# A change to a kernel

A Trainium2 kernel in raw Bass. Each change is traced through the code before it is run; then its result is given, and at the end why.

## The inputs

From the reference program:

~~~python
kernel_name = 'mk_xattn_ffn_d1_seqx_r8_b5b2c8'
~~~

The reference program's inputs, by name, type and shape:

~~~text
x: float32 [8, 128, 512]
ctx_4096: float32 [8, 128, 512]
pos_BxS2: int32 [8, 128]
mask_BxSxS2_ik0: int32 [8, 128, 128]
L0_xattn_Wq: float32 [512, 4096]
L0_xattn_Wk: float32 [512, 1024]
L0_xattn_Wv: float32 [512, 1024]
L0_xattn_Wo: float32 [4096, 512]
L0_ffn_router_weight: float32 [64, 512]
L0_ffn_router_bias: float32 [64]
L0_ffn_expert_bias: float32 [64, 512]
~~~

## The kernel

This version passes the check below. Parts that the changes do not touch are left out, as marked.

~~~python
from contextlib import ExitStack
import numpy as np
import concourse.bass as bass
from concourse import mybir
F32 = mybir.dt.float32
F32R = mybir.dt.float32r
BF16 = mybir.dt.bfloat16
I32 = mybir.dt.int32
ALU = mybir.AluOpType
ACT = mybir.ActivationFunctionType
X_AXIS = mybir.AxisListType.X
B, S, E = 8, 128, 512
KV, GH, D = 8, 4, 128
NX, TOP = 64, 8
MAX_POS, THETA = 512, 10000.0
EPS = 1e-5
SCALE = float(D) ** -0.5
MASKED = -(2.0**100)
P = 128
W = 512
# ... lines 21 to 26 stand in the diff
STEPS = KV * B
FIRST = 2
PAIR = 2
HALVES = 2
A11, A12, S2, S3, S1, S4, A22 = range(7)
B11, B21, T3, B22, T1, T2, T4 = range(7)
PIECES = 4
W0, W3, W1, W2 = range(PIECES)
U_V = 0
U_K = U_V + KB * B
KK = KV * NH
# ... lines 38 to 42 left out
KEYS = [(g, half) for g in range(KV) for half in range(NH)]
RA, RB = 2, 4
B_O = KB * C
FF = 2
# ... lines 47 to 49 left out
def xattn_ffn(nc, x, ctx, pos, mask, rope, wq, wk, wv, wo, router, router_bias, expert_bias, out):
    v_dram = nc.dram_tensor("v_dram", (KV * NH * P, HB * D), F32, kind="Internal").ap()
    k_dram = nc.dram_tensor("k_dram", (KV * P, T), F32, kind="Internal").ap()
    with ExitStack() as stack:
        kib = 1024
        base = -(-nc.sbuf_base // 32) * 32
        def at(name, cols, dt, offset, parts=P):
            return nc.alloc_sbuf_tensor_at(name, [parts] + cols, dt, offset=base + int(offset * kib))
        def bank(name):
            return stack.enter_context(nc.psum_tensor(name, [P, W], F32))
        def sem(name):
            return stack.enter_context(nc.semaphore(name))
        x_hi = at("x_hi", [7, HALVES, W], F32R, 0)
        x_lo = at("x_lo", [7, HALVES, W], F32R, 28)
        x_raw = at("x_raw", [7, HALVES, W], F32, 28)
        resid = at("resid", [B, E], F32, 56)
        cosT = at("cosT", [T], F32, 72)
        sinT = at("sinT", [T], F32, 76)
        mask_bias = at("mask_bias", [B, S], BF16, 80)
# ... lines 69 to 71 left out
        w_sum = at("w_sum", [4, HALVES * P], F32, 98)
# ... lines 73 to 76 left out
        ebias = at("ebias", [E], F32, 110)
# ... lines 78 to 81 left out
        mask_in = at("mask_in", [B, S], I32, 52)
        ff_y = at("ff_y", [FF, E], F32, 0)
        ff_eb_hi = at("ff_eb_hi", [E], F32R, 4)
        ff_eb_lo = at("ff_eb_lo", [E], F32R, 6)
        ff_xT = at("ff_xT", [E], F32, 8)
        ff_out = at("ff_out", [2, E], F32, 10)
        ff_logit = at("ff_logit", [NX], F32, 14)
        ff_exp = at("ff_exp", [FF, NX], F32, 14.25)
        ff_rest = at("ff_rest", [FF, NX], F32, 14.75)
        ff_kept = at("ff_kept", [NX], F32, 15.25)
        ff_split = at("ff_split", [2, NX], F32R, 15.5)
        ff_splitT = at("ff_splitT", [S], F32R, 16)
        ff_colsum = at("ff_colsum", [NX], F32, 16.5)
        ff_shift = at("ff_shift", [2, NX], F32, 16.75)
        ff_rsum = at("ff_rsum", [FF], F32, 17.25)
# ... lines 97 to 102 stand in the diff
        wk_hi = [at(f"wk{r}_hi", [C, D], F32R, o) for r, o in enumerate(wk_at)]
        wk_lo = [at(f"wk{r}_lo", [C, D], F32R, o + 2) for r, o in enumerate(wk_at)]
        qT = at("qT", [NH, GH, W], F32, 112)
        w_hi = [at("w0_hi", [7, HALVES, P], F32R, 128), at("w1_hi", [7, HALVES, P], F32R, 176)]
        w_lo = [at("w0_lo", [7, HALVES, P], F32R, 135), at("w1_lo", [7, HALVES, P], F32R, 183)]
        routerT = at("routerT", [C, NX], F32, 142)
        rbias = at("rbias", [NX], F32, 143)
        ones = at("ones", [P], F32, 143.25)
        ctxT_hi = at("ctxT_hi", [C, T], F32R, 144)
        ctxT_lo = at("ctxT_lo", [C, T], F32R, 160)
        wo_hi = at("wo_hi", [GH, E], F32R, 144)
        wo_lo = at("wo_lo", [GH, E], F32R, 152)
        oT_hi = at("oT_hi", [W], F32R, 160)
        oT_lo = at("oT_lo", [W], F32R, 162)
        probs = at("probs", [2, GH, S], F32, 164)
# ... lines 118 to 125 left out
        x_norm = at("x_norm", [2, E], F32, 194)
        rot = at("rot", [2, W], F32, 202)
        rot_key = at("rot_key", [W], F32, 110)
        ident = at("ident", [P], F32, 206)
# ... lines 130 to 142 left out
        ff_mv = at("ff_mv", [2], F32, 207.09375)
        ff_var = at("ff_var", [1], F32, 207.125)
# ... lines 145 to 147 left out
        ff_sum = at("ff_sum", [FF], F32, 207.25)
# ... lines 149 to 154 left out
        probT = bank("probT")
        attnT = bank("attnT")
        outp0, bank_c = bank("outp0"), bank("bank_c")
        early_banks = [bank_a, bank_b, outp0, bank_c]
        cycle_banks = [(bank_a, bank_b, bank_c), (outp0, probT, attnT)]
        table_bank = [score[0], score[1], probT, attnT]
        mixes = [bank_b] * (B - 4) + [score[0], bank_b, score[1], attnT]
        logit_bank = [bank_a] * (B - 1) + [probT]
        x_bank = [probT, attnT]
# ... lines 164 to 203 left out
        sin_done = sem("sin_done")
        rope_done = sem("rope_done")
        k_hi = sem("k_hi")
        k_lo = sem("k_lo")
        w_summed = sem("w_summed")
        a_hi = sem("a_hi")
        a_lo = sem("a_lo")
# ... lines 211 to 216 stand in the diff
        m4_done = sem("m4_done")
        m5_done = sem("m5_done")
        m6_done = sem("m6_done")
        m7_done = sem("m7_done")
        s_done = sem("s_done")
        t_done = sem("t_done")
        u_done = sem("u_done")
# ... lines 224 to 234 left out
        pt_lo = sem("pt_lo")
# ... lines 236 to 238 left out
        ot_hi = sem("ot_hi")
        ot_lo = sem("ot_lo")
        o_done = sem("o_done")
        acc_done = sem("acc_done")
        f_stats = sem("f_stats")
        f_mv = sem("f_mv")
        f_var = sem("f_var")
        f_rstd = sem("f_rstd")
        f_mr = sem("f_mr")
# ... lines 248 to 252 left out
        f_xT = sem("f_xT")
        f_xTs = sem("f_xTs")
        f_raw = sem("f_raw")
        f_logit = sem("f_logit")
        f_max = sem("f_max")
        f_exp = sem("f_exp")
# ... lines 259 to 261 left out
        f_kept = sem("f_kept")
        f_khi = sem("f_khi")
        f_klo = sem("f_klo")
        f_ksum = sem("f_ksum")
        f_weight = sem("f_weight")
        f_scale = sem("f_scale")
        f_bias = sem("f_bias")
        f_y = sem("f_y")
        f_keptT = sem("f_keptT")
        f_keptTs = sem("f_keptTs")
        f_mix = sem("f_mix")
        f_out = sem("f_out")
# ... lines 274 to 304 left out
        def _(sp):
# ... lines 306 to 325 left out
            def load_ctx(half, c):
                cols = slice(half * W, (half + 1) * W)
# ... lines 328 to 332 left out
            def store_v(i):
                half, b = i // B, i % B
                sp.wait_ge(proj_free, U_V + i + 1)
                sp.dma_start(v_tiles[b // HB, b % HB, :, half * GH:(half + 1) * GH, :],
                             heads(v_stage[:, i % VS, :])).then_inc(dma_vout[i % VS], 16)
            def store_k(k):
                g, half = KEYS[k]
                i = k - NH
                sp.wait_ge(rope_done, k + 1)
                sp.dma_start(k_dram[g * P:(g + 1) * P, half * W:(half + 1) * W], k_stage[:, key_slot(i), :]).then_inc(
                    dma_kout[key_slot(i)], 16)
            def load_v(g, half):
                sp.dma_start(v_raw[:, half, :], v_dram[bass.ds(g * (NH * P) + half * P, P), :]).then_inc(dma_v[half], 16)
            def load_k(g, half):
                cols = slice(half * W, (half + 1) * W)
                sp.dma_start(kT[:, cols], k_dram[bass.ds(g * P, P), cols]).then_inc(dma_k[half], 16)
# ... lines 349 to 354 left out
            for i in range(RB, KB * C):
                sp.wait_ge(b_lo, i - RB + 1)
# ... lines 357 to 360 left out
            sp.dma_start(mask_in[:, :, :], mask).then_inc(dma_mask, 16)
            for i in range(KB * B):
# ... lines 363 to 365 left out
                if i == 6:
                    sp.wait_ge(b_lo, KB * C)
                    load_pair(0, 0)
                if 9 <= i < 9 + KV - RA:
                    load_wk(RA + i - 9)
            sp.dma_start(routerT[:, :, :], router).then_inc(dma_router, 16)
            sp.dma_start(rbias[:, :], router_bias.unsqueeze(0).broadcast_to([P, NX])).then_inc(dma_ffn, 16)
            sp.wait_ge(x_ps, B)
            for h in range(2):
                load_wo(0, h)
            for k in range(NH, KK):
# ... lines 377 to 379 left out
                if k == 10:
                    sp.wait_ge(a_lo, PIECES * PAIR)
                    for h in range(2, GH):
                        load_wo(0, h)
                if k == 11:
                    for i in range(VS):
                        sp.wait_ge(dma_vout[i], 16 * len(range(i, KB * B, VS)))
# ... lines 387 to 390 left out
            sp.dma_start(ebias[0:NX, :], expert_bias).then_inc(dma_ffn, 16)
            sp.dma_start(ebias[NX:2 * NX, :], expert_bias).then_inc(dma_ffn, 16)
            def stream(g, pairs):
                for h in range(GH):
                    load_wo(g + 1, h)
                sp.wait_ge(qk_done, HB + g * B)
                load_k(g + 1, 0)
                sp.wait_ge(pv_done, HB + g * B)
# ... lines 399 to 401 left out
                sp.wait_ge(qk_done, B + g * B)
                load_k(g + 1, 1)
                if pairs > 1:
                    load_pair(6, g)
                sp.wait_ge(pv_done, B + g * B)
                load_v(g + 1, 1)
            with sp.Fori(0, KV - 3) as g:
# ... lines 409 to 419 stand in the diff
                k0, g, per = k
                pool.wait_ge(rot_done, k0 + 1 + g * per)
                pool.tensor_tensor(rot_of(k0), rot_of(k0), sinT[:, half * W:(half + 1) * W],
                                   ALU.mult).then_inc(sin_done, 1)
            def lo_b(dst, hi, slot, count):
                pool.wait_ge(b_hi, count)
                pool.tensor_tensor(dst, ring_b[:, slot, :], hi.bitcast(F32), ALU.subtract).then_inc(b_lo, 1)
# ... lines 427 to 430 left out
            def sums12(p, g):
# ... lines 432 to 436 left out
                sum_w(S1, pair[:, 1, 0:2 * P], pair[:, 1, 2 * P:], ALU.add, p, g)
                sum_w(S2, w_sum[:, S1 - S2, :], pair[:, 0, 0:2 * P], ALU.subtract, p, g, after=1)
            def sum3(p, g):
                pair = pair_of(p)
                sum_w(S3, pair[:, 0, 0:2 * P], pair[:, 1, 0:2 * P], ALU.subtract, p, g)
            def sum4(p, g):
                sum_w(S4, pair_of(p)[:, 0, 2 * P:], w_sum[:, 0, :], ALU.subtract, p, g, after=2)
            def lo_w(piece, p, g):
# ... lines 445 to 448 left out
                elif piece == W3:
                    dst, src, top = lo[:, A22], halves(pair_of(p)[:, 1, 2 * P:]), hi[:, A22]
# ... lines 451 to 457 left out
                pool.tensor_tensor(dst, src, top.bitcast(F32), ALU.subtract).then_inc(a_lo, 1)
            pool.memset(ident[:, :], 0.0).then_inc(ident_done, 1)
            pool.memset(power[:, :], -0.5).then_inc(power_done, 1)
            pool.wait_ge(ident_done, 1)
            pool.affine_select(out=ident[:, :], in_=ident[:, :], compare_op=ALU.not_equal, fill=1.0, base=0,
                               pattern=[[-1, P]], channel_multiplier=1).then_inc(ident_done, 1)
# ... lines 464 to 479 left out
            def sum_x(q):
                cols = slice(q * 2 * S, (q + 1) * 2 * S)
                pool.wait_ge(x_copied, (q + 1) * HB)
                pool.tensor_tensor(x_raw[:, T1, :, cols], x_raw[:, T3, :, cols], x_raw[:, B11, :, cols], ALU.subtract).then_inc(x_summed, 1)
                pool.wait_ge(x_summed, 4 * q + 1)
                pool.tensor_tensor(x_raw[:, T3, :, cols], x_raw[:, B22, :, cols], x_raw[:, T3, :, cols], ALU.subtract).then_inc(x_summed, 1)
                pool.tensor_tensor(x_raw[:, T2, :, cols], x_raw[:, B22, :, cols], x_raw[:, T1, :, cols], ALU.subtract).then_inc(x_summed, 1)
                pool.wait_ge(x_summed, 4 * q + 3)
                pool.tensor_tensor(x_raw[:, T4, :, cols], x_raw[:, B21, :, cols], x_raw[:, T2, :, cols], ALU.subtract).then_inc(x_summed, 1)
# ... lines 489 to 543 left out
            def step(g, b, first=False, lead=True, last=False):
# ... lines 545 to 583 left out
                if last and b == 1:
                    pool.wait_ge(f_ebhi, 1)
                    pool.tensor_tensor(ff_eb_lo[:, :], ebias[:, :], ff_eb_hi[:, :].bitcast(F32), ALU.subtract).then_inc(f_eblo, 1)
# ... lines 587 to 597 left out
            def ffn_rstd(b):
                pool.wait_ge(f_var, b + 1)
                if b >= 2:
                    pool.wait_ge(f_bias, b - 1)
                pool.tensor_tensor(ff_rstd[:, b % 2:b % 2 + 1], ff_var[:, :], power[:, 0:1], ALU.pow).then_inc(f_rstd, 1)
                pool.wait_ge(f_rstd, b + 1)
                pool.tensor_tensor(ff_mr[:, b % 2:b % 2 + 1], ff_mv[:, 0:1], ff_rstd[:, b % 2:b % 2 + 1], ALU.mult).then_inc(f_mr, 1)
            def ffn_split(b):
                pool.wait_ge(f_rest, b + 1)
                if b >= 1:
                    pool.wait_ge(f_klo, b)
                pool.tensor_tensor(ff_kept[:, :], ff_exp[:, b % FF, :], ff_rest[:, b % FF, :], ALU.subtract).then_inc(f_kept, 1)
                pool.wait_ge(f_kept, b + 1)
                if b >= 1:
                    pool.wait_ge(f_keptT, b)
                pool.tensor_copy(ff_split[:, 0, :], ff_kept[:, :]).then_inc(f_khi, 1)
                pool.wait_ge(f_khi, b + 1)
                pool.tensor_tensor(ff_split[:, 1, :], ff_kept[:, :], ff_split[:, 0, :].bitcast(F32), ALU.subtract).then_inc(f_klo, 1)
            def ffn_weight(b):
                pool.wait_ge(f_ksum, b + 1)
                pool.wait_ge(f_rsum, b + 1)
                if b >= 1:
                    pool.wait_ge(f_bias, b)
                pool.tensor_tensor(ff_weight[:, :], ff_kept_sum[:, :], ff_rsum[:, b % FF:b % FF + 1], ALU.mult).then_inc(f_weight, 1)
                pool.wait_ge(f_weight, b + 1)
                pool.wait_ge(f_rstd, b + 1)
                pool.wait_ge(f_mr, b + 1)
                if b >= 2:
                    pool.wait_ge(f_y, b - 1)
                pool.tensor_scalar(ff_scale[:, b % 2:b % 2 + 1], ff_weight[:, :], ff_rstd[:, b % 2:b % 2 + 1], 1.0,
                                   ALU.mult, ALU.add).then_inc(f_scale, 1)
                pool.tensor_scalar(ff_bias[:, b % 2:b % 2 + 1], ff_weight[:, :], ff_mr[:, b % 2:b % 2 + 1], -1.0,
                                   ALU.mult, ALU.mult).then_inc(f_bias, 1)
            for b in range(B):
                step(0, b, first=True)
            with pool.Fori(1, KV - 2) as g:
                for b in range(B):
                    step(g, b)
            for b in range(B):
# ... lines 637 to 646 stand in the diff
            def swap_halves(src, k, g=0, per=0):
                ahead = 2 if k >= KK else 3
                if k >= ahead:
                    act.wait_ge(rope_done, k - ahead + 1 + g * per)
                act.activation(rot_of(k)[0:HALF], src[HALF:P], ACT.Copy)
                act.activation(rot_of(k)[HALF:P], src[0:HALF], ACT.Copy).then_inc(rot_done, 1)
            def swap_c21(p, k, g):
# ... lines 654 to 664 left out
            def keep_s(p, g):
# ... lines 666 to 668 left out
                act.activation(parts_of(p)[0][:, :], banks_of(p)[0][:, :], ACT.Copy).then_inc(s_done, 1)
            def keep_t(p, g):
# ... lines 671 to 673 left out
                act.activation(parts_of(p)[1][:, :], banks_of(p)[0][:, :], ACT.Copy).then_inc(t_done, 1)
            def keep_u(p, g):
# ... lines 676 to 678 left out
                act.activation(parts_of(p)[2][:, :], banks_of(p)[0][:, :], ACT.Copy).then_inc(u_done, 1)
            def hi_w(piece, p, g):
# ... lines 681 to 685 left out
                elif piece == W3:
                    wait_pair(act, 1, p, g)
                    dst, src, used = hi[:, A22:A22 + 1], pair[:, 1, 2 * P:], m4_done
# ... lines 689 to 696 left out
                act.activation(dst.rearrange("p a c k -> p (a c k)"), src, ACT.Copy).then_inc(a_hi, 1)
            def hi_b(dst, slot):
                act.activation(dst, ring_b[:, slot, :], ACT.Copy).then_inc(b_hi, 1)
# ... lines 700 to 702 left out
            def copy_table(half):
                for kind, dst in enumerate((cosT, sinT)):
                    i = 2 * half + kind
                    act.wait_ge(table_ps, i + 1)
                    act.activation(dst[:, half * W:(half + 1) * W], table_bank[i][:, :], ACT.Copy).then_inc(table_done, 1)
            def hi_ctx(half, c):
                cols = slice(half * W, (half + 1) * W)
                act.wait_ge(dma_ctx[half * C + c], 16)
                act.activation(ctxT_hi[:, c, cols], ctx_in[:, c, cols], ACT.Copy).then_inc(ctx_hi, 1)
# ... lines 712 to 714 left out
            def hi_wk(r):
                act.wait_ge(dma_a[r % RA], 16 * (r // RA + 1))
                act.activation(wk_hi[r % WK][:, :, :], chunks(ring_a[:, r % RA, :]), ACT.Copy).then_inc(k_hi, 1)
# ... lines 718 to 723 left out
            def hi_x(i, q):
                cols = slice(q * 2 * S, (q + 1) * 2 * S)
# ... lines 726 to 792 left out
            def exps(p, count, first=False, heads_of=range(GH)):
# ... lines 794 to 797 left out
                for h in heads_of:
                    last = act.activation(probs[:, p, h, :], heads(score[p][:, :])[:, h, :], ACT.Exp,
                                          bias=negmax[:, p, h:h + 1], accum_out=sums[:, p, h:h + 1])
# ... lines 801 to 839 left out
            def step(g, b, first=False, lead=True, last=False):
# ... lines 841 to 863 left out
                if last and b == 1:
                    act.wait_ge(dma_ffn, 48)
                    act.activation(ff_eb_hi[:, :], ebias[:, :], ACT.Copy).then_inc(f_ebhi, 1)
                if last and b == 2:
                    act.wait_ge(f_colsum, 1)
                    act.activation(ff_colsum[:, :], bank_b[:, 0:NX], ACT.Copy, scale=-1.0).then_inc(f_colsums, 1)
# ... lines 870 to 901 left out
                if b == 0 and not first:
                    for h in range(3 if last else 2):
                        act.wait_ge(o_done, n * GH - GH + h + 1)
                        hi_wo(g, h)
                act.wait_ge(pv_done, n + 1)
                if not (first and b == 0):
                    act.wait_ge(o_done, n * GH)
                act.activation(oT_hi[:, :], attnT[:, :], ACT.Copy).then_inc(ot_hi, 1)
# ... lines 910 to 918 left out
            def ffn(b, part):
                if part == 0 and b >= 4:
                    ffn_kept(b - 4)
                if part == 0 and b >= 3:
                    ffn_exp(b - 3)
                if part == 0 and b >= 4:
                    ffn_scale(b - 4)
                if part == 1 and b >= 2:
                    ffn_xT(b - 2)
            def ffn_xT(b):
                act.wait_ge(f_xT, b + 1)
                if b >= 1:
                    act.wait_ge(f_raw, b)
                act.activation(ff_xT[:, :], logit_bank[b][:, :], ACT.Copy).then_inc(f_xTs, 1)
            def ffn_scale(b):
                act.wait_ge(f_scale, b + 1)
                act.wait_ge(f_bias, b + 1)
                if b >= FF:
                    act.wait_ge(f_out, b - FF + 1)
                act.activation(ff_y[:, b % FF, :], resid[:, b, :], ACT.Identity,
                               bias=ff_bias[:, b % 2:b % 2 + 1], scale=ff_scale[:, b % 2:b % 2 + 1]).then_inc(f_y, 1)
# ... lines 940 to 946 stand in the diff
            def ffn_kept(b):
                act.wait_ge(f_keptT, b + 1)
                if b >= 1:
                    act.wait_ge(f_mix, b)
                act.activation(ff_splitT[:, :], mixes[b][:, 0:S], ACT.Copy).then_inc(f_keptTs, 1)
            for b in range(B):
                step(0, b, first=True)
            with act.Fori(1, KV - 2) as g:
                for b in range(B):
                    step(g, b)
            for b in range(B):
# ... lines 958 to 976 stand in the diff
                dve.wait_ge(rot_done, k + 1 + g * per)
                dve.tensor_tensor(dst, src, cosT[:, half * W:(half + 1) * W], ALU.mult).then_inc(proj_free, 1)
            def add_rotated(k, g, per, src, dst):
                dve.wait_ge(sin_done, k + 1 + g * per)
                dve.wait_ge(proj_free, U_K + k + 1 + g * per)
                dve.tensor_tensor(dst, src, rot_of(k), ALU.add).then_inc(rope_done, 1)
            dve.memset(rot[:, 0, :], 0.0).then_inc(warm_done, 1)
            dve.wait_ge(dma_pos, 16)
            dve.tensor_scalar(pos_wrap[:, :], pos_in[:, :], 0.0, float(MAX_POS), ALU.is_lt, ALU.mult).then_inc(pos_wrapped, 1)
            dve.wait_ge(pos_wrapped, 1)
            dve.tensor_tensor(pos_sum[:, :], pos_in[:, :], pos_wrap[:, :], ALU.add).then_inc(pos_summed, 1)
            dve.wait_ge(pos_summed, 1)
            dve.tensor_scalar(pos_idx[:, :], pos_sum[:, :], 0.0, float(MAX_POS - 1), ALU.max, ALU.min).then_inc(pos_done, 1)
            def lo_ctx(half, c):
                cols = slice(half * W, (half + 1) * W)
                dve.wait_ge(ctx_hi, half * C + c + 1)
                dve.tensor_tensor(ctxT_lo[:, c, cols], ctx_in[:, c, cols], ctxT_hi[:, c, cols].bitcast(F32),
                                  ALU.subtract).then_inc(ctx_lo, 1)
            for c in range(C):
                lo_ctx(0, c)
                dve.wait_ge(b_hi, c + 1)
                dve.tensor_tensor(wv_lo[0][:, c, :], ring_b[:, c, :], wv_hi[0][:, c, :].bitcast(F32),
                                  ALU.subtract).then_inc(b_lo, 1)
# ... lines 1000 to 1006 left out
            def normalise_x(j):
# ... lines 1008 to 1010 left out
                dve.tensor_scalar(x_norm[:, j % 2, :], resid[:, b, :], x_mv[:, b, 0:1], x_rstd[:, b:b + 1],
                                  ALU.subtract, ALU.mult).then_inc(norm_done, 1)
            def lo_wk(r):
                dve.wait_ge(k_hi, r + 1)
                dve.tensor_tensor(wk_lo[r % WK][:, :, :], chunks(ring_a[:, r % RA, :]), wk_hi[r % WK][:, :, :].bitcast(F32),
                                  ALU.subtract).then_inc(k_lo, 1)
            X_BLOCKS = B11, B21, B22, T1, T2, T3, T4
            def lo_x(i, q):
                cols = slice(q * 2 * S, (q + 1) * 2 * S)
                dve.wait_ge(x_summed, 4 * (q + 1))
                dve.wait_ge(xhi_done, 7 * q + i + 1)
                dve.tensor_tensor(x_lo[:, X_BLOCKS[i], :, cols], x_raw[:, X_BLOCKS[i], :, cols],
                                  x_hi[:, X_BLOCKS[i], :, cols].bitcast(F32), ALU.subtract).then_inc(xlo_done, 1)
            for i in range(V_ACT):
                copy_values(i)
                if i in (3, 5):
                    half = 0 if i == 3 else 1
                    dve.wait_ge(dma_x[half], 16)
                    for b in range(half * HB, (half + 1) * HB):
                        dve.bn_stats(x_stats[:, b, :], resid[:, b, :]).then_inc(x_counted, 1)
                if i == 5:
                    dve.wait_ge(x_counted, B)
                    for b in range(B):
                        dve.bn_aggr(x_mv[:, b, :], x_stats[:, b, :]).then_inc(x_averaged, 1)
                    dve.wait_ge(x_averaged, B)
                    dve.tensor_scalar(x_var[:, :], x_mv[:, :, 1], EPS, None, ALU.add).then_inc(var_done, 1)
                if i == 6:
                    dve.wait_ge(dma_mask, 16)
                    dve.tensor_scalar(mask_bias[:, :, :], mask_in[:, :, :], 0.0, MASKED, ALU.is_equal, ALU.mult).then_inc(mask_done, 1)
# ... lines 1040 to 1123 left out
            def accumulate(b, count, first, last):
                dve.wait_ge(o_done, count * GH)
                if not first:
                    dve.wait_ge(acc_done, count - B)
                dve.tensor_tensor(resid[:, b, :], resid[:, b, :], out_bank(b, last)[:, :], ALU.add).then_inc(acc_done, 1)
# ... lines 1129 to 1138 left out
            def stored(slot):
# ... lines 1140 to 1176 left out
            def step(g, b, first=False, lead=True, last=False):
# ... lines 1178 to 1233 left out
                if last and b == 0:
                    dve.wait_ge(b_hi, B_O + GH + g * GH)
                    dve.tensor_tensor(wo_lo[:, GH - 1, :], ring_b[:, GH - 1, :], wo_hi[:, GH - 1, :].bitcast(F32),
                                      ALU.subtract).then_inc(last_lo, 1)
                if ahead and last:
                    invert_sums(b % 2, n + FIRST + 1)
                if last and b == B - 1:
                    ffn_stats(b - 1)
                if last and b >= B - 2:
                    ffn_max(b - 2)
            def ffn_stats(b):
                dve.wait_ge(acc_done, B * (KV - 1) + b + 1)
                dve.bn_stats(ff_stats[:, :], resid[:, b, :]).then_inc(f_stats, 1)
                dve.wait_ge(f_stats, b + 1)
                if b >= 1:
                    dve.wait_ge(f_mr, b)
                dve.bn_aggr(ff_mv[:, :], ff_stats[:, :]).then_inc(f_mv, 1)
                dve.wait_ge(f_mv, b + 1)
                if b >= 1:
                    dve.wait_ge(f_rstd, b)
                dve.tensor_scalar(ff_var[:, :], ff_mv[:, 1:2], EPS, None, ALU.add).then_inc(f_var, 1)
            def ffn_max(b):
                dve.wait_ge(f_mr, b + 1)
# ... lines 1257 to 1259 left out
                dve.scalar_tensor_tensor(ff_shift[:, b % 2, :], ff_colsum[:, :], ff_mr[:, b % 2:b % 2 + 1], rbias[:, :],
                                         ALU.mult, ALU.add).then_inc(f_shift, 1)
                dve.wait_ge(f_shift, b + 1)
                dve.wait_ge(f_rstd, b + 1)
                dve.wait_ge(f_raw, b + 1)
                if b >= 1:
                    dve.wait_ge(f_exp, b)
                dve.scalar_tensor_tensor(ff_logit[:, :], logit_bank[b][:, 0:NX], ff_rstd[:, b % 2:b % 2 + 1], ff_shift[:, b % 2, :],
                                         ALU.mult, ALU.add).then_inc(f_logit, 1)
                dve.wait_ge(f_logit, b + 1)
                dve.tensor_reduce(ff_negmax[:, :], ff_logit[:, :], X_AXIS, ALU.max, negate=True).then_inc(f_max, 1)
            def ffn_keep(b):
                exp, rest = ff_exp[:, b % FF, :], ff_rest[:, b % FF, :]
                dve.wait_ge(f_exp, b + 1)
# ... lines 1274 to 1280 stand in the diff
                dve.reciprocal(ff_rsum[:, b % FF:b % FF + 1], ff_sum[:, b % FF:b % FF + 1]).then_inc(f_rsum, 1)
# ... lines 1282 to 1298 stand in the diff
                    dve.wait_ge(dma_out[b % 2], 16 * (b // 2))
                dve.wait_ge(f_mix, b + 1)
                dve.scalar_tensor_tensor(ff_out[:, b % 2, :], mixes[b][:, :], ff_rsum[:, b % FF:b % FF + 1], ff_y[:, b % FF, :],
                                         ALU.mult, ALU.add).then_inc(f_out, 1)
            for b in range(B):
                step(0, b, first=True)
            with dve.Fori(1, KV - 2) as g:
                for b in range(B):
                    step(g, b)
            for b in range(B):
# ... lines 1309 to 1325 stand in the diff
                s_hi, s_lo, m_hi, m_lo = operands
                pe.matmul(ps, s_hi, m_hi, start=start, stop=False)
                pe.matmul(ps, s_hi, m_lo, start=False, stop=False)
                return pe.matmul(ps, s_lo, m_hi, start=False, stop=stop)
            def three(ps, pairs):
                for i, operands in enumerate(pairs):
                    last = pair(ps, operands, i == 0, i == len(pairs) - 1)
                return last
            def product(ps, r, i, j, start, stop):
                for c in range(HALVES):
                    w, m = (w_hi[r][:, i, c, :], w_lo[r][:, i, c, :]), (x_hi[:, j, c, :], x_lo[:, j, c, :])
                    pe.matmul(ps[:, :], w[0], m[0], start=start and c == 0, stop=False, skip_group_check=True)
                    pe.matmul(ps[:, :], w[0], m[1], start=False, stop=False, skip_group_check=True)
                    last = pe.matmul(ps[:, :], w[1], m[0], start=False, stop=stop and c == HALVES - 1, skip_group_check=True)
# ... lines 1340 to 1372 left out
            def transpose_table(half):
                for b in range(half * HB, (half + 1) * HB):
                    pe.wait_ge(dma_table[b], 16)
                for kind in range(2):
                    i = 2 * half + kind
                    for b in range(HB):
                        last = pe.transpose(table_bank[i][:, b * S:(b + 1) * S], table[:, half * HB + b, kind * D:(kind + 1) * D],
# ... lines 1380 to 1428 left out
            for k, (g, half) in enumerate(KEYS):
# ... lines 1430 to 1433 left out
                cols = slice(half * W, (half + 1) * W)
# ... lines 1435 to 1448 left out
            def output(b, n, first, fresh, g, last, between=None, last_group=False):
                ps = out_bank(b, last)
                pe.wait_ge(ot_hi, n + 1)
                if not first:
                    pe.wait_ge(acc_done, n - 1 if last and b else n)
                def by_hi(h):
                    cols = slice(h * S, (h + 1) * S)
                    pe.matmul(ps[:, :], oT_hi[:, cols], wo_hi[:, h, :], start=h == 0, stop=False)
                def by_lo(h, stop=False):
                    cols = slice(h * S, (h + 1) * S)
                    return pe.matmul(ps[:, :], oT_hi[:, cols], wo_lo[:, h, :], start=False, stop=stop)
                def low(h, stop=False):
                    cols = slice(h * S, (h + 1) * S)
                    return pe.matmul(ps[:, :], oT_lo[:, cols], wo_hi[:, h, :], start=False, stop=stop)
                if fresh and last_group:
                    for h in range(GH):
                        pe.wait_ge(b_hi, B_O + h + 1 + g * GH)
                        by_hi(h)
                    pe.wait_ge(ot_lo, n + 1)
                    for h in range(GH):
                        low(h)
                    for h in range(GH):
                        if h < GH - 1:
                            pe.wait_ge(b_lo, B_O + h + 1 + g * GH)
                        else:
                            pe.wait_ge(last_lo, 1)
                        by_lo(h, h == GH - 1).then_inc(o_done, 1)
                    return
                def rounded(h):
                    if fresh:
                        pe.wait_ge(b_lo, B_O + h + 1 + g * GH)
                    if between:
                        between(h)
                    by_hi(h)
                    by_lo(h)
                rounded(0)
                rounded(1)
                pe.wait_ge(ot_lo, n + 1)
                low(0).then_inc(o_done, 1)
                low(1).then_inc(o_done, 1)
                for h in range(2, GH):
                    rounded(h)
                    low(h, h == GH - 1).then_inc(o_done, 1)
            def step(g, b, first=False, lead=True, last=False):
# ... lines 1493 to 1502 left out
                for h in range(GH):
                    ins = pe.transpose(probT[:, h * S:(h + 1) * S], probs[:, b % 2, h, :], ident[:, :])
# ... lines 1505 to 1532 left out
                cols = slice(b % HB * D, (b % HB + 1) * D)
# ... lines 1534 to 1552 left out
            def ffn_colsum():
                pe.wait_ge(dma_router, 16)
                pe.wait_ge(ones_done, 1)
                pe.wait_ge(c11_done, PAIR * KV)
# ... lines 1557 to 1559 left out
            def ffn_xT(b):
                pe.wait_ge(acc_done, B * (KV - 1) + b + 1)
                if b == 0:
                    pe.wait_ge(proj_free, U_K + Q0 + 5 + (KV - 2) * B)
                elif b < B - 1:
                    pe.wait_ge(f_logit, b)
                else:
                    pe.wait_ge(pt_lo, STEPS)
                for c in range(C):
                    last = pe.transpose(logit_bank[b][:, c * P:(c + 1) * P], resid[:, b, c * P:(c + 1) * P], ident[:, :])
                last.then_inc(f_xT, 1)
            def ffn_logits(b):
                pe.wait_ge(f_xTs, b + 1)
                for c in range(C):
                    last = pe.matmul(logit_bank[b][:, 0:NX], ff_xT[:, c * P:(c + 1) * P], routerT[:, c, :], start=c == 0, stop=c == C - 1)
                last.then_inc(f_raw, 1)
            def ffn_kept(b):
                pe.wait_ge(f_klo, b + 1)
                if b == 0:
                    pe.wait_ge(f_colsums, 1)
                elif mixes[b] == bank_b:
                    pe.wait_ge(f_out, b if b < B - 4 else b - 1)
                elif b < B - 1:
                    pe.wait_ge(exp_done, STEPS)
                else:
                    pe.wait_ge(ot_lo, STEPS)
                pe.transpose(mixes[b][:, 0:S], ff_split[:, :, :].rearrange("p a k -> p (a k)").bitcast(F32), ident[:, :]).then_inc(f_keptT, 1)
            def ffn_mix(b):
                pe.wait_ge(f_keptTs, b + 1)
                if b == 0:
                    pe.wait_ge(f_ebhi, 1)
                    pe.wait_ge(f_eblo, 1)
                pe.matmul(mixes[b][:, :], ff_splitT[:, :], ff_eb_hi[:, :], start=True, stop=False)
                pe.matmul(mixes[b][:, :], ff_splitT[:, :], ff_eb_lo[:, :], start=False, stop=True).then_inc(f_mix, 1)
# ... lines 1594 to 1621 left out
            pe.wait_ge(c22_done, PAIR)
            pe.wait_ge(proj_free, U_K + KK + 5)
            for b in range(B):
                step(0, b, first=True)
            with pe.Fori(1, KV - 2) as g:
                for b in range(B):
                    step(g, b)
            for b in range(B):
# ... lines 1630 to 1652 stand in the diff
    cos, sin = np.cos(angle), np.sin(angle)
    return np.concatenate([cos, cos, -sin, sin], axis=1).astype(np.float32)
def kernel(x, ctx_4096, pos_BxS2, mask_BxSxS2_ik0, L0_xattn_Wq, L0_xattn_Wk, L0_xattn_Wv, L0_xattn_Wo,
           L0_ffn_router_weight, L0_ffn_router_bias, L0_ffn_expert_bias):
    import concourse.bacc as bacc
    from concourse.bass_utils import run_bass_kernel_spmd
    def tiled(w, n):
        return w.reshape(C, P, n, D).transpose(2, 1, 0, 3).reshape(n, P, C * D)
    arrays = {
        "x": x,
        "ctx": np.asarray(ctx_4096).reshape(T, E).T,
# ... lines 1664 to 1666 left out
        "wq": tiled(np.asarray(L0_xattn_Wq), KV * GH).reshape(KV * GH * P, C * D),
        "wk": tiled(np.asarray(L0_xattn_Wk), KV),
        "wv": L0_xattn_Wv,
        "wo": L0_xattn_Wo,
        "router": np.asarray(L0_ffn_router_weight).reshape(NX, C, P).transpose(2, 1, 0),
# ... lines 1672 to 1676 left out
    ins = [nc.dram_tensor(k, a.shape, mybir.dt.from_np(a.dtype), kind="ExternalInput").ap() for k, a in arrays.items()]
    out = nc.dram_tensor("out", (B, S, E), F32, kind="ExternalOutput").ap()
    xattn_ffn(nc, *ins, out)
    return run_bass_kernel_spmd(nc, [arrays], core_ids=[0]).results[0]["out"]
~~~

## The check

Each version is built for the chip and then run in the instruction-level simulator with its race detector on. The run must end, and the outputs must be finite and agree with the reference within bounds. A version can fail by a data race, a semaphore race, a deadlock, NaN or inf, wrong values, a read of memory that it has not written, or a refusal by the build. The simulator fills memory that was never written with NaN and refuses most reads of bytes that still belong to an earlier tile.

## Change 1, to the kernel above

~~~diff
--- before.py
+++ after.py
@@ -21,6 +21,7 @@
 C = E // P
 T = B * S
 HALF = D // 2
+HE = E // 2
 HB = W // S
 NH = T // W
 KB = KV // GH
@@ -97,6 +98,8 @@
         ff_weight = at("ff_weight", [1], F32, 17.28125)
         ff_scale = at("ff_scale", [2], F32, 17.3125)
         ff_bias = at("ff_bias", [2], F32, 17.34375)
+        ff_parts = at("ff_parts", [2, NX], F32R, 18)
+        ff_stats2 = at("ff_stats2", [2, 6], F32, 18.5)
         wv_hi = [at("wv0_hi", [C, W], F32R, 112), at("wv1_hi", [C, W], F32R, 128)]
         wv_lo = [at("wv0_lo", [C, W], F32R, 120), at("wv1_lo", [C, W], F32R, 136)]
         wk_at = 112, 116, 120, 124, 106, 102
@@ -211,6 +214,10 @@
         b_hi = sem("b_hi")
         b_lo = sem("b_lo")
         last_lo = sem("last_lo")
+        o_half = sem("o_half")
+        acc_half = sem("acc_half")
+        f_ehi = sem("f_ehi")
+        f_elo = sem("f_elo")
         m1_done = sem("m1_done")
         m2_done = sem("m2_done")
         m3_done = sem("m3_done")
@@ -409,11 +416,13 @@
                 stream(g, 2)
             stream(KV - 3, 1)
             stream(KV - 2, 0)
-            for b in range(B):
+            for b in range(B - 1):
                 sp.wait_ge(f_out, b + 1)
                 sp.dma_start(out[b], ff_out[:, b % 2, :]).then_inc(dma_out[b % 2], 16)
-            for i, stored in enumerate(dma_out):
-                sp.wait_ge(stored, 16 * len(range(i, B, 2)))
+            sp.wait_ge(f_out, B)
+            sp.dma_start(out[B - 1, :, 0:HE], ff_out[:, (B - 1) % 2, 0:HE]).then_inc(dma_out[(B - 1) % 2], 16)
+            sp.wait_ge(dma_out[0], 16 * (B // 2))
+            sp.wait_ge(dma_out[1], 16 * (B // 2 + 1))
         @block.gpsimd
         def _(pool):
             def rotate(k, half):
@@ -637,10 +646,21 @@
                 step(KV - 2, b, lead=False)
             for b in range(B):
                 step(KV - 1, b, last=True)
+            def ffn_parts(b):
+                pool.wait_ge(f_exp, b + 1)
+                if b > B - 3:
+                    pool.wait_ge(f_klo, b)
+                pool.tensor_copy(ff_parts[:, 0, :], ff_exp[:, b % FF, :]).then_inc(f_ehi, 1)
+                pool.wait_ge(f_ehi, b - (B - 3) + 1)
+                pool.tensor_tensor(ff_parts[:, 1, :], ff_exp[:, b % FF, :], ff_parts[:, 0, :].bitcast(F32),
+                                   ALU.subtract).then_inc(f_elo, 1)
             ffn_rstd(B - 2)
+            ffn_parts(B - 3)
             ffn_weight(B - 3)
+            ffn_parts(B - 2)
             ffn_rstd(B - 1)
             ffn_weight(B - 2)
+            ffn_parts(B - 1)
             ffn_weight(B - 1)
         @block.scalar
         def _(act):
@@ -940,7 +960,7 @@
             def ffn_exp(b):
                 act.wait_ge(f_max, b + 1)
                 if b >= FF:
-                    act.wait_ge(f_kept, b - FF + 1)
+                    act.wait_ge(f_klo if b == B - 1 else f_kept, b - FF + 1)
                     act.wait_ge(f_rsum, b - FF + 1)
                 act.activation(ff_exp[:, b % FF, :], ff_logit[:, :], ACT.Exp, bias=ff_negmax[:, :],
                                accum_out=ff_sum[:, b % FF:b % FF + 1]).then_inc(f_exp, 1)
@@ -958,19 +978,37 @@
                 step(KV - 2, b, lead=False)
             for b in range(B):
                 step(KV - 1, b, last=True)
+            def last_xT(x):
+                act.wait_ge(f_xT, B + x)
+                if x == 0:
+                    act.wait_ge(f_raw, B - 1)
+                cols = slice(x * HE, (x + 1) * HE)
+                act.activation(ff_xT[:, cols], logit_bank[B - 1][:, cols], ACT.Copy).then_inc(f_xTs, 1)
+            def last_scale(x):
+                b = B - 1
+                act.wait_ge(f_scale, B)
+                act.wait_ge(f_bias, B)
+                act.wait_ge(f_out, b - FF + 1)
+                cols = slice(x * HE, (x + 1) * HE)
+                act.activation(ff_y[:, b % FF, cols], resid[:, b, cols], ACT.Identity,
+                               bias=ff_bias[:, b % 2:b % 2 + 1], scale=ff_scale[:, b % 2:b % 2 + 1]).then_inc(f_y, 1)
             ffn_kept(B - 4)
             ffn_exp(B - 3)
+            ffn_xT(B - 2)
             ffn_scale(B - 4)
-            ffn_xT(B - 2)
             ffn_kept(B - 3)
+            last_xT(0)
             ffn_exp(B - 2)
+            last_xT(1)
             ffn_scale(B - 3)
-            ffn_xT(B - 1)
             ffn_kept(B - 2)
             ffn_exp(B - 1)
             ffn_scale(B - 2)
             ffn_kept(B - 1)
-            ffn_scale(B - 1)
+            last_scale(0)
+            last_scale(1)
+            act.wait_ge(f_out, B + 1)
+            act.dma_start(out[B - 1, :, HE:E], ff_out[:, (B - 1) % 2, HE:E]).then_inc(dma_out[(B - 1) % 2], 16)
         @block.vector
         def _(dve):
             def times_cos(src, k, g, per, dst, half):
@@ -1274,7 +1312,7 @@
                 dve.max(ff_top[:, :], exp).then_inc(f_top, 1)
                 dve.wait_ge(f_top, b + 1)
                 if b >= 2:
-                    dve.wait_ge(f_kept, b - 1)
+                    dve.wait_ge(f_klo if b == B - 1 else f_kept, b - 1)
                 dve.match_replace(rest, ff_top[:, :], exp, 0.0).then_inc(f_rest, 1)
                 if b >= 2:
                     dve.wait_ge(f_out, b - 1)
@@ -1282,17 +1320,13 @@
                 if b >= 1:
                     dve.wait_ge(f_weight, b)
                 dve.tensor_reduce(ff_kept_sum[:, :], ff_top[:, :], X_AXIS, ALU.add).then_inc(f_ksum, 1)
-                if b < B - 3:
-                    return
+            def ffn_pick(b):
                 dve.wait_ge(f_rest, b + 1)
+                dve.wait_ge(f_elo, b - (B - 3) + 1)
                 dve.wait_ge(f_klo, b)
-                dve.tensor_tensor(ff_kept[:, :], exp, rest, ALU.subtract).then_inc(f_kept, 1)
-                dve.wait_ge(f_kept, b + 1)
-                if b >= 1:
-                    dve.wait_ge(f_keptT, b)
-                dve.tensor_copy(ff_split[:, 0, :], ff_kept[:, :]).then_inc(f_khi, 1)
-                dve.wait_ge(f_khi, b + 1)
-                dve.tensor_tensor(ff_split[:, 1, :], ff_kept[:, :], ff_split[:, 0, :].bitcast(F32), ALU.subtract).then_inc(f_klo, 1)
+                dve.wait_ge(f_keptT, b)
+                dve.scalar_tensor_tensor(ff_split[:, :, :], ff_rest[:, b % FF, :].unsqueeze(1).broadcast_to([P, 2, NX]), 0.0,
+                                         ff_parts[:, :, :].bitcast(F32), ALU.is_equal, ALU.mult).then_inc(f_klo, 1)
             def ffn_out(b):
                 dve.wait_ge(f_y, b + 1)
                 if b >= 2:
@@ -1309,17 +1343,50 @@
                 step(KV - 2, b, lead=False)
             for b in range(B):
                 step(KV - 1, b, last=True)
+            def last_sum(x):
+                b, cols = B - 1, slice(x * HE, (x + 1) * HE)
+                if x == 0:
+                    dve.wait_ge(o_half, 1)
+                    dve.wait_ge(acc_done, STEPS - B)
+                else:
+                    dve.wait_ge(o_done, STEPS * GH)
+                dve.tensor_tensor(resid[:, b, cols], resid[:, b, cols], bank_c[:, cols], ALU.add).then_inc(
+                    (acc_half, acc_done)[x], 1)
+                if x == 0:
+                    dve.wait_ge(acc_half, 1)
+                else:
+                    dve.wait_ge(acc_done, STEPS)
+                dve.bn_stats(ff_stats2[:, x, :], resid[:, b, cols]).then_inc(f_stats, 1)
+            def last_variance():
+                dve.wait_ge(f_stats, B + 1)
+                dve.wait_ge(f_mr, B - 1)
+                dve.bn_aggr(ff_mv[:, :], ff_stats2[:, :, :].rearrange("p a k -> p (a k)")).then_inc(f_mv, 1)
+                dve.wait_ge(f_mv, B)
+                dve.wait_ge(f_rstd, B - 1)
+                dve.tensor_scalar(ff_var[:, :], ff_mv[:, 1:2], EPS, None, ALU.add).then_inc(f_var, 1)
+            def last_out(x):
+                b, cols = B - 1, slice(x * HE, (x + 1) * HE)
+                dve.wait_ge(f_y, B + x)
+                dve.wait_ge(dma_out[b % 2], 16 * (b // 2))
+                dve.wait_ge(f_mix, B + x)
+                dve.scalar_tensor_tensor(ff_out[:, b % 2, cols], mixes[b][:, cols], ff_rsum[:, b % FF:b % FF + 1],
+                                         ff_y[:, b % FF, cols], ALU.mult, ALU.add).then_inc(f_out, 1)
+            last_sum(0)
             ffn_keep(B - 3)
+            ffn_pick(B - 3)
             ffn_out(B - 4)
             ffn_max(B - 2)
-            accumulate(B - 1, STEPS, False, True)
-            ffn_stats(B - 1)
+            last_sum(1)
+            last_variance()
             ffn_keep(B - 2)
             ffn_max(B - 1)
+            ffn_pick(B - 2)
             ffn_out(B - 3)
             ffn_keep(B - 1)
+            ffn_pick(B - 1)
             ffn_out(B - 2)
-            ffn_out(B - 1)
+            last_out(0)
+            last_out(1)
         @block.tensor
         def _(pe):
             def pair(ps, operands, start, stop):
@@ -1630,23 +1697,60 @@
                 step(KV - 2, b, lead=False)
             for b in range(B):
                 step(KV - 1, b, last=True)
-            def tail(h):
-                if h == 1:
-                    ffn_xT(B - 2)
-                if h == 2:
-                    ffn_mix(B - 4)
-                if h == GH - 1:
-                    ffn_logits(B - 2)
-                    ffn_kept(B - 3)
+            def last_output(x, part, which):
+                e = slice(x * HE, (x + 1) * HE)
+                for h in which:
+                    cols = slice(h * S, (h + 1) * S)
+                    ins = pe.matmul(bank_c[:, e], (oT_hi, oT_hi, oT_lo)[part][:, cols], (wo_hi, wo_lo, wo_hi)[part][:, h, e],
+                                    start=part == 0 and h == 0, stop=part == 2 and h == GH - 1, skip_group_check=True)
+                    if x == 1 and part == 2:
+                        ins.then_inc(o_done, 1)
+                return ins
+            def last_xT(x):
+                pe.wait_ge(pt_lo, STEPS)
+                if x == 0:
+                    pe.wait_ge(acc_half, 1)
+                else:
+                    pe.wait_ge(acc_done, STEPS)
+                for c in range(x * HALVES, (x + 1) * HALVES):
+                    ins = pe.transpose(probT[:, c * P:(c + 1) * P], resid[:, B - 1, c * P:(c + 1) * P], ident[:, :])
+                ins.then_inc(f_xT, 1)
+            def last_logits():
+                for x in range(HALVES):
+                    pe.wait_ge(f_xTs, B + x)
+                    for c in range(x * HALVES, (x + 1) * HALVES):
+                        ins = pe.matmul(logit_bank[B - 1][:, 0:NX], ff_xT[:, c * P:(c + 1) * P], routerT[:, c, :],
+                                        start=c == 0, stop=c == C - 1)
+                ins.then_inc(f_raw, 1)
             ffn_kept(B - 4)
-            output(B - 1, STEPS - 1, False, False, KV - 1, True, tail)
+            heads_all = range(GH)
+            pe.wait_ge(ot_hi, STEPS)
+            pe.wait_ge(acc_done, STEPS - 2)
+            last_output(0, 0, heads_all)
+            last_output(0, 1, heads_all)
+            pe.wait_ge(ot_lo, STEPS)
+            last_output(0, 2, heads_all).then_inc(o_half, 1)
+            ffn_xT(B - 2)
+            last_output(1, 0, heads_all)
+            ffn_mix(B - 4)
+            last_output(1, 1, heads_all)
+            ffn_logits(B - 2)
+            last_output(1, 2, range(0, 2))
+            ffn_kept(B - 3)
+            last_xT(0)
+            last_output(1, 2, range(2, GH))
             ffn_mix(B - 3)
-            ffn_xT(B - 1)
-            ffn_logits(B - 1)
+            last_xT(1)
+            last_logits()
             ffn_kept(B - 2)
             ffn_mix(B - 2)
             ffn_kept(B - 1)
-            ffn_mix(B - 1)
+            pe.wait_ge(f_keptTs, B)
+            for x in range(HALVES):
+                e = slice(x * HE, (x + 1) * HE)
+                pe.matmul(mixes[B - 1][:, e], ff_splitT[:, :], ff_eb_hi[:, e], start=True, stop=False, skip_group_check=True)
+                pe.matmul(mixes[B - 1][:, e], ff_splitT[:, :], ff_eb_lo[:, e], start=False, stop=True,
+                          skip_group_check=True).then_inc(f_mix, 1)
 def rope_table():
     inv = (np.float32(1.0) / np.float32(THETA) ** (np.arange(0, D, 2, dtype=np.float32) / np.float32(D))).astype(np.float32)
     angle = np.arange(MAX_POS, dtype=np.float32)[:, None] * inv[None, :]
~~~

### Trace

1. The hunks, with B=8, E=512, GH=4, KV=8, STEPS=64, C=4, HE=256.
- Constants: `HE`.
- SBUF: new `ff_parts` [2,64] F32R at 18 KiB and `ff_stats2` [2,6] at 18.5 KiB.
- Semaphores: `o_half`, `acc_half`, `f_ehi`, `f_elo`.
- SP: stores b=0..6 whole and columns 0:256 of b=7; final waits `dma_out[0]`>=64, `dma_out[1]`>=80.
- Pool: new `ffn_parts(5,6,7)`.
- ACT `ffn_exp`: b=7 waits on `f_klo` instead of `f_kept`.
- ACT tail: `last_xT`, `last_scale` in halves, reordering, a store of columns 256:512.
- DVE `ffn_keep`: b=7 waits on `f_klo`; its split block becomes `ffn_pick`.
- DVE tail: `last_sum`, `last_variance`, `last_out` in halves.
- PE tail: `output(7)` becomes `last_output` in column halves of `bank_c`; `last_xT` into `probT`; `last_logits`; the last mix in column halves of `mixes[7]` = `attnT`.

2. SBUF placement. `ff_parts` is 2×64×4 = 512 bytes, 18 to 18.5 KiB; `ff_stats2` is 48 bytes from 18.5. `ff_bias` ends at 17.35 KiB. Both lie over `x_hi` (0 to 28 KiB), like the `ff_` tensors from `ff_y` to `ff_bias`. The first write, `ffn_parts(5)`, waits `f_exp`>=6, well after `ffn_colsum` waited `c11_done` at `PAIR * KV`. The lines with the last `x_hi` reads are left out.

3. Split counts. Pool's `ffn_split` serves b=0..4, since DVE returned early for `b < B - 3`, so `f_kept` now stops at 5. `ffn_exp(6)` waits `f_kept`>=5, and `ffn_keep(6)` waits `f_kept`>=5: both are met. For b=7 both wait `f_klo`>=6, which `ffn_pick(5)` raises. That pick waited `f_elo`>=1, so Pool's reads of `ff_exp` slot 1 are finished, and the pick itself is the reader of `ff_rest` slot 1. `ffn_parts(6)` overwrites `ff_parts` after `f_klo`>=6 and `ffn_parts(7)` after >=7, each behind the pick that read it. `f_ehi` and `f_elo` run 1, 2, 3 against waits `b - 5 + 1`. The counts agree.

4. Value of the pick. `(rest == 0.0) * parts` keeps the high and low parts where `match_replace` wrote 0.0. An entry whose exp is itself 0 has parts 0. This equals the old `exp - rest` split. Both tensor inputs are in SBUF and start at partition 0.

5. Is there a cycle in the tails?
- ACT: kept4, exp5, xT6, scale4, kept5, last_xT0, exp6, last_xT1, scale5, kept6, exp7, scale6, kept7, last_scale.
- DVE `last_sum(0)` needs `o_half`, which PE raises after `ffn_kept(4)` and the first half, with no dependence on the DVE tail.
- `keep5` needs exp5; `pick5` needs Pool `parts5` and `f_keptT`>=5 from PE `ffn_kept(4)`; `out4` needs scale4 and PE `mix4`; `max6` needs `f_raw`>=7 from `ffn_logits(6)`, which needs ACT xT6.
- PE `ffn_kept(5)` needs `f_klo`>=6 and `f_out`>=4. `last_xT(0)` needs `acc_half`.
- ACT kept5 precedes last_xT0; PE's second half then ends and `o_done` reaches 256 through four increments, as `output` gave.
- Pool: weight5 needs `f_ksum`>=6; parts6 needs exp6; rstd7 needs `f_var`>=8, and `last_variance` precedes `keep6` on DVE.

Every wait has a producer that does not depend on it. No deadlock appears.

6. Counts for the halves. `f_xT`: 7 from b=0..6, then 8 and 9. `f_xTs`: 8, 9. `f_stats`: 7, then 9 = B+1. `f_y`, `f_mix`, `f_out`: 8, 9. `acc_done` reaches 64 in `last_sum(1)`. All match their waits.

7. `dma_out[1]` takes stores 1, 3, 5 and two halves: 80. The wait in `last_out` is >=48; both halves are issued only after `f_out`>=8, which follows that wait, so only stores 1, 3, 5 can fill 48. The final wait asks for the full 80. Two queues share the semaphore, but no partial value is waited on while both are in flight.

8. PSUM written-bits. In `bank_c`, half 0 is complete (all three parts) before `last_output(1, 0, ...)` issues `start=True`. That clears bits but not data, and half 0 gets no further matmul. The mix in `attnT` follows the same order. The sums are right.

9. Is `bank_c` kept to one engine at a time? The Trainium skill, PSUM — Partial Sum Buffer, states that two engines on the same bank and quadrant collide even on disjoint columns, and that guarding goes by bank rather than address. `bank_c` is [128, 512] fp32, one bank, and both halves span all four quadrants.
- DVE `last_sum(0)` reads `bank_c[:, 0:256]` after `o_half`>=1 and signals `acc_half`.
- PE, after the `o_half` increment, runs `ffn_xT(6)` with waits `acc_done`>=63 and `f_logit`>=6. `accumulate(6)` and `ffn_max(5)` raise those inside `step(KV - 1, 7, last=True)`, before `last_sum(0)` on DVE.
- PE then issues `last_output(1, 0, heads_all)`, writing `bank_c[:, 256:512]` with no wait.
- PE's first wait that follows `last_sum(0)` comes later: `f_klo`>=6 in `ffn_kept(5)`, then `acc_half` in `last_xT(0)`.

Nothing orders the DVE read against at least the four matmuls of part 0. The earlier code read the bank only after `o_done`>=256. This is an unordered PE write and DVE read of one bank.

10. `probT`. ACT `last_xT(0)` reads columns 0:256 after `f_xT`>=8 and raises `f_xTs` to 8. PE `last_xT(1)` writes columns 256:512 after `pt_lo`>=64 and `acc_done`>=64 only. On the way, `ffn_mix(5)` waits `f_keptTs`>=6 from ACT kept5, which precedes last_xT0. `acc_done`>=64 follows `max6`, which waits `f_exp`>=6 (exp5), also earlier on ACT. So a second same-bank pair is unordered. In `last_logits` the first matmul writes `probT[:, 0:64]` after `f_xTs`>=8 only, while ACT `last_xT(1)` reads columns 256:512 after `f_xT`>=9; the two become ready together. A third pair.

11. `attnT`. DVE `last_out(0)` reads columns 0:256 after `f_mix`>=8, while PE issues the x=1 matmuls into 256:512 immediately, with no wait. The read also needs `f_y`>=8, which ACT raises after kept7, but that does not order it after the second pair of matmuls. A fourth pair.

12. Build and first writes. `bn_aggr` takes a [P,12] view of two records of 6; the Trainium skill does not say what widths it accepts, and the shape of `ff_stats` is left out. Both records are written before `f_stats`>=9. ACT may issue a plain DMA. `ff_parts` is written under its name before each pick. The printed lines give no ground for a refusal.

13. Weighing. Counts, wait order and values close in steps 3 to 8. Steps 9 to 11 leave four pairs of accesses by two engines to one PSUM bank on disjoint columns with no semaphore between them. The missing order holds on every schedule. The first met is the DVE read of `bank_c[:, 0:256]` in `last_sum(0)` against `last_output(1, 0, heads_all)`. The forecast is a data race in the form of a PSUM bank conflict.

Verdict before the run: it fails with a data race (chance of passing: 10 in 100).

### Result

The version failed with a data race.

~~~text
PsumBankConflict: PSUM bank conflict (core 0): DVE READ(bank_c) and the earlier PE WRITE(bank_c) both use PSUM bank 7, partitions 0-31, and nothing orders them: the earlier instruction is PE instruction #2665 and engine DVE is only synchronized with PE instructions through #2651.
Prior Instruction I-5898 :  PE Matmult out=[dt.float32@bank_c_set+256:[[512, 128], [1, 256]]] in=[dt.float32r@wo_lo_117_set+1792:[[2048, 128], [1, 256]], dt.float32r@oT_hi_118_set+384:[[512, 128], [1, 128]]] start_tensor_calc=False stop_tensor_calc=False tile_size=(128, 128) tile_position=(0, 0) 
Current Instruction I-3561 : DVE TensorTensor wait:S[acc_done]>=56 out=[dt.float32@resid_52_set+3584:[[4096, 128], [1, 256]]] in=[dt.float32@resid_52_set+3584:[[4096, 128], [1, 256]], dt.float32@bank_c_set:[[512, 128], [1, 256]]] op=AluOpType.add  update:S[acc_half]++1
~~~

## Why change 1 failed

Another version passed the same check. Against the failing version (the hunks that bear on the fault; one other is left out):

~~~diff
--- before.py
+++ after.py
@@ -983,7 +983,7 @@
                 if x == 0:
                     act.wait_ge(f_raw, B - 1)
                 cols = slice(x * HE, (x + 1) * HE)
-                act.activation(ff_xT[:, cols], logit_bank[B - 1][:, cols], ACT.Copy).then_inc(f_xTs, 1)
+                act.activation(ff_xT[:, cols], (probT, attnT)[x][:, cols], ACT.Copy).then_inc(f_xTs, 1)
             def last_scale(x):
                 b = B - 1
                 act.wait_ge(f_scale, B)
@@ -1350,7 +1350,7 @@
                     dve.wait_ge(acc_done, STEPS - B)
                 else:
                     dve.wait_ge(o_done, STEPS * GH)
-                dve.tensor_tensor(resid[:, b, cols], resid[:, b, cols], bank_c[:, cols], ALU.add).then_inc(
+                dve.tensor_tensor(resid[:, b, cols], resid[:, b, cols], (bank_c, outp0)[x][:, cols], ALU.add).then_inc(
                     (acc_half, acc_done)[x], 1)
                 if x == 0:
                     dve.wait_ge(acc_half, 1)
@@ -1369,7 +1369,7 @@
                 dve.wait_ge(f_y, B + x)
                 dve.wait_ge(dma_out[b % 2], 16 * (b // 2))
                 dve.wait_ge(f_mix, B + x)
-                dve.scalar_tensor_tensor(ff_out[:, b % 2, cols], mixes[b][:, cols], ff_rsum[:, b % FF:b % FF + 1],
+                dve.scalar_tensor_tensor(ff_out[:, b % 2, cols], (attnT, outp0)[x][:, cols], ff_rsum[:, b % FF:b % FF + 1],
                                          ff_y[:, b % FF, cols], ALU.mult, ALU.add).then_inc(f_out, 1)
             last_sum(0)
             ffn_keep(B - 3)
@@ -1701,19 +1701,20 @@
                 e = slice(x * HE, (x + 1) * HE)
                 for h in which:
                     cols = slice(h * S, (h + 1) * S)
-                    ins = pe.matmul(bank_c[:, e], (oT_hi, oT_hi, oT_lo)[part][:, cols], (wo_hi, wo_lo, wo_hi)[part][:, h, e],
-                                    start=part == 0 and h == 0, stop=part == 2 and h == GH - 1, skip_group_check=True)
+                    ins = pe.matmul((bank_c, outp0)[x][:, e], (oT_hi, oT_hi, oT_lo)[part][:, cols], (wo_hi, wo_lo, wo_hi)[part][:, h, e],
+                                    start=part == 0 and h == 0, stop=part == 2 and h == GH - 1)
                     if x == 1 and part == 2:
                         ins.then_inc(o_done, 1)
                 return ins
             def last_xT(x):
-                pe.wait_ge(pt_lo, STEPS)
                 if x == 0:
+                    pe.wait_ge(pt_lo, STEPS)
                     pe.wait_ge(acc_half, 1)
                 else:
+                    pe.wait_ge(ot_lo, STEPS)
                     pe.wait_ge(acc_done, STEPS)
                 for c in range(x * HALVES, (x + 1) * HALVES):
-                    ins = pe.transpose(probT[:, c * P:(c + 1) * P], resid[:, B - 1, c * P:(c + 1) * P], ident[:, :])
+                    ins = pe.transpose((probT, attnT)[x][:, c * P:(c + 1) * P], resid[:, B - 1, c * P:(c + 1) * P], ident[:, :])
                 ins.then_inc(f_xT, 1)
             def last_logits():
                 for x in range(HALVES):
@@ -1748,9 +1750,8 @@
             pe.wait_ge(f_keptTs, B)
             for x in range(HALVES):
                 e = slice(x * HE, (x + 1) * HE)
-                pe.matmul(mixes[B - 1][:, e], ff_splitT[:, :], ff_eb_hi[:, e], start=True, stop=False, skip_group_check=True)
-                pe.matmul(mixes[B - 1][:, e], ff_splitT[:, :], ff_eb_lo[:, e], start=False, stop=True,
-                          skip_group_check=True).then_inc(f_mix, 1)
+                pe.matmul((attnT, outp0)[x][:, e], ff_splitT[:, :], ff_eb_hi[:, e], start=True, stop=False)
+                pe.matmul((attnT, outp0)[x][:, e], ff_splitT[:, :], ff_eb_lo[:, e], start=False, stop=True).then_inc(f_mix, 1)
 def rope_table():
     inv = (np.float32(1.0) / np.float32(THETA) ** (np.arange(0, D, 2, dtype=np.float32) / np.float32(D))).astype(np.float32)
     angle = np.arange(MAX_POS, dtype=np.float32)[:, None] * inv[None, :]
~~~

Rule, from the Trainium skill, PSUM — Partial Sum Buffer, and matched by the message: two engines on one bank and 32-partition quadrant need a semaphore between them, even on disjoint columns.

The DVE instruction is `last_sum(0)`: `resid` offset 3584 = 7×512, wait `acc_done`>=56, reading columns 0:256 of `bank_c` once `o_half` is 1. The PE instruction is head 3 of `last_output(1, 1, heads_all)`: `wo_lo` offset 1792 = 3×512+256, output `bank_c`+256. The gap from #2651 to #2665 is 14, which fits 4 transposes, 4 matmuls, 2 mix matmuls and 4 matmuls, so #2651 is likely the `o_half` matmul. No PE wait before `ffn_kept(B - 3)` depends on the read. Before the change, `accumulate` read only after `o_done`>=256.

The repair cures this: `(bank_c, outp0)[x]` in `last_output` and `last_sum` moves the second half to another bank. The other same-bank pairs that the trace named are gone too: `(probT, attnT)[x]` splits the transposes, which also leaves the first `last_logits` matmul ordered by `f_xTs`, and `(attnT, outp0)[x]` splits the mix. Their failure was not run.

A chip would be harmed whenever the accesses overlap: the same page reports `PSUM_COLLISION`, status 1004, with mostly wrong data for the reader. Not run on a chip.

The trace in hindsight. Step 9 decided it. Its "at least the four matmuls of part 0" was a lower bound: ten second-half matmuls (4+4+2) precede `ffn_kept(B - 3)` unordered, and the message names the eighth.

Steps resting on left-out lines: step 2 (last `x_hi` reads), step 3 (Pool's `ffn_split` serving b=0..4), step 5 (producers inside `step`), step 6 (the calls inside `step` behind its counts), step 9 (where `accumulate` runs for b=6), step 12 (shape of `ff_stats`).

The run settles that the build accepts the 12-wide `bn_aggr` input and the ACT store. In its printed hunks (one is left out), the passing version keeps the counts, the pick and the placements of steps 2 to 7, which settles them for the simulator only. The pairs of steps 10 and 11 were not reached.

To carry over. When a matmul output is split into column halves so that another engine can read the first half early, check whether both halves lie in one PSUM bank. If they do, look for a semaphore between that read and every TensorE write of the second half.
